# A change to a kernel

A Trainium2 kernel in raw Bass. Each change is traced through the code before it is run; then its result is given, and at the end why.

## The inputs

From the reference program:

~~~python
kernel_name = 'mk_dlrm_tower_d1_rec_r8_b2b877'
~~~

The reference program's inputs, by name, type and shape:

~~~text
dense_ctx: float32 [512, 16]
ids: int32 [512, 32]
tbl_0: float32 [125000, 16]
tbl_1: float32 [1250, 16]
tbl_2: float32 [125000, 16]
tbl_3: float32 [125000, 16]
tbl_4: float32 [1250, 16]
tbl_5: float32 [12500, 16]
tbl_6: float32 [1250, 16]
tbl_7: float32 [1000, 16]
tbl_8: float32 [12500, 16]
tbl_9: float32 [125000, 16]
tbl_10: float32 [1000, 16]
tbl_11: float32 [125000, 16]
tbl_12: float32 [12500, 16]
tbl_13: float32 [1000, 16]
tbl_14: float32 [1000, 16]
tbl_15: float32 [1000, 16]
tbl_16: float32 [1250, 16]
tbl_17: float32 [12500, 16]
tbl_18: float32 [125000, 16]
tbl_19: float32 [1250, 16]
tbl_20: float32 [125000, 16]
tbl_21: float32 [1000, 16]
tbl_22: float32 [1250, 16]
tbl_23: float32 [1000, 16]
tbl_24: float32 [1250, 16]
tbl_25: float32 [1250, 16]
tbl_26: float32 [1250, 16]
tbl_27: float32 [1250, 16]
tbl_28: float32 [12500, 16]
tbl_29: float32 [1000, 16]
tbl_30: float32 [1250, 16]
tbl_31: float32 [1000, 16]
W_top1: float32 [208, 512]
b_top1: float32 [512]
W_top2: float32 [512, 256]
b_top2: float32 [256]
W_top3: float32 [256, 1]
L0_rec_W0: float32 [32, 32, 64]
L0_rec_W1: float32 [32, 64, 64]
L0_rec_W2: float32 [32, 64, 64]
~~~

## The kernel

This version passes the check below.

~~~python
from contextlib import ExitStack
import numpy as np
import concourse.bass as bass
from concourse import mybir
F32 = mybir.dt.float32
I32 = mybir.dt.int32
ALU = mybir.AluOpType
ACT = mybir.ActivationFunctionType
AXIS = mybir.AxisListType
B, M, D, K = 512, 32, 16, 64
SAMPLES = [8, 16, 24] + [32] * 6 + [16]
NP = len(SAMPLES)
START = [sum(SAMPLES[:_p]) for _p in range(NP + 1)]
C = max(SAMPLES) * D
GATHERS = [M * _n // 128 for _n in SAMPLES for _t in range(2)]
GATHERS_BEFORE = [sum(GATHERS[:_k]) for _k in range(2 * NP + 1)]
ROWS = 2 * M
DELTAS = 4
H = 32
H1, H2 = 512, 256
N1, N2 = H1 // 128, H2 // 128
EARLY = NP - 2
EARLY_COLUMNS, LATE = 2 * START[EARLY], 2 * (START[NP] - START[EARLY])
NV = 3
NZP = 3
R0_SLOTS, R1_SLOTS = 3, 3
GATHERED = 4
SPLIT = 1
STAGES = [(0, 0, "all"), (1, 0, "all"), (0, 1, "all"), (2, 0, "all"), (1, 1, "all"), (0, 2, "all"), (2, 1, "form 0"),
          (1, 2, "all"), (0, 3, "all"), (2, 1, "form 1")]
for _p in range(SPLIT + 2, NP):
    STAGES.append((1, _p, "all"))
    if _p + 1 < NP:
        STAGES.append((0, _p + 1, "all"))
    STAGES.append((2, _p - 1, "all"))
STAGES.append((2, NP - 1, "all"))
FORM0 = [(_n, _p) for _n, _p, _part in STAGES if _n > 0 and _part != "form 1"]
FORM1 = [(_n, _p) for _n, _p, _part in STAGES if _part != "form 0"]
GATHERS_FIRST = GATHERS_BEFORE[8]
def pool_chunks(n, p):
    few = {(1, 0): 0, (2, 0): 0, (1, 1): 0, (2, 1): 0, (1, 2): 2, (2, 6): 4, (2, 7): 6, (2, 8): 6, (2, 9): 4}
    return few.get((n, p), 4 if n == 1 else 2)
def form_buffer(n, p):
    return 0 if n == 1 or p == NP - 1 else 1
def form_loads(n, p):
    return NP + 1 if (n, p) == (2, NP - 1) else p + 1
def vector_units(n, p):
    if n == 0:
        return [(0, 0, 0, 4)]
    chunks = pool_chunks(n, p)
    units = [(0, 0, 0, 4), (0, 1, 0, 4), (1, 0, 0, 4 - max(0, chunks - 4))]
    if chunks < 4:
        units.append((1, 1, 0, 4 - chunks))
    return units
def pool_units(n, p):
    if n == 0:
        return []
    chunks = pool_chunks(n, p)
    first = 4 - min(4, chunks)
    units = [(1, s, s + 2) for s in range(first, 4, 2)]
    return units + [(0, s, s + 2) for s in range(4 - max(0, chunks - 4), 4, 2)]
VECTOR_AT, POOL_BEFORE = {}, {}
for _n, _p, _part in STAGES:
    _count = len(vector_units(_n, _p))
    for _k in {"all": range(_count), "form 0": range(2), "form 1": range(2, _count)}[_part]:
        VECTOR_AT[_n, _p, _k] = len(VECTOR_AT)
_w = 0
for _stage in FORM1:
    POOL_BEFORE[_stage] = _w
    _w += len(pool_units(*_stage))
def pool_after_q(stage, q):
    last = [k for k, unit in enumerate(pool_units(*stage)) if unit[0] == q]
    return POOL_BEFORE[stage] + last[-1] + 1 if last else None
def vector_after(stage):
    return VECTOR_AT[stage[0], stage[1], len(vector_units(*stage)) - 1] + 1
def pool_after(stage):
    return POOL_BEFORE[stage] + len(pool_units(*stage))
def selections(n, p):
    return FORM0.index((n, p)) + 1
def build(nc, table, ids, base, w0, w0_mirror, not_twice, w12, select, dense, w_top1, b_top1, w_top2, b_top2, w_top3,
          out):
    x0_dram = nc.dram_tensor("x0_rows", (NP, 2, ROWS * C), F32).ap()
    with ExitStack() as ctx:
        def sb(name, shape, dt=F32):
            return ctx.enter_context(nc.sbuf_tensor(name, shape, dt))
        def sem(name):
            return ctx.enter_context(nc.semaphore(name))
        ids_all = sb("ids_all", [128, GATHERS_BEFORE[-1]], I32)
        table_base = sb("table_base", [128, GATHERS_BEFORE[-1]], I32)
        row_index = sb("row_index", [128, GATHERS_BEFORE[-1]], I32)
        gathered_rows = sb("gathered_rows", [128, GATHERED, max(GATHERS), D])
        h_form = sb("h_form", [128, 2, C])
        r0_forms = sb("r0_forms", [128, R0_SLOTS, 2, 4, C])
        r1_forms = sb("r1_forms", [128, R1_SLOTS, 2, 4, C])
        xj1_forms = [sb(f"xj1_forms{k}", [128, 2, C]) for k in range(2)]
        z_vector = sb("z_vector", [128, NV, 2, 4, C])
        z_pool = sb("z_pool", [128, NZP, 2, 2, C])
        z_square = sb("z_square", [128, 2, C])
        w0_sb = sb("w0_sb", [128, 5, K])
        w0_extra = sb("w0_extra", [128, 4, K])
        fold_mask = sb("fold_mask", [128, 1])
        w12_sb = sb("w12_sb", [128, 2, 2, 8, K])
        select_sb = sb("select_sb", [128, 128])
        x_sb = [sb(f"x{n + 1}_sb", [128, C]) for n in range(3)]
        d_sums = sb("d_sums", [128, 3, B // 2])
        w_top1_sb = sb("w_top1_sb", [128, 2, H1])
        w_top2_sb = sb("w_top2_sb", [128, N1, H2])
        w_top3_sb = sb("w_top3_sb", [128, N2])
        b_top1_sb = sb("b_top1_sb", [128, N1])
        b_top2_sb = sb("b_top2_sb", [128, N2])
        spare = r0_forms[:, (NP - 3) % R0_SLOTS].rearrange("p t s c -> p (t s c)")
        spare_at = [0]
        def from_spare(columns):
            at = spare_at[0]
            spare_at[0] += columns
            return spare[:, at:at + columns]
        top_in = from_spare(2 * B).rearrange("p (f t c) -> p f t c", f=2, t=2)
        hidden1 = from_spare(N1 * EARLY_COLUMNS).rearrange("p (k c) -> p k c", k=N1)
        hidden2 = from_spare(N2 * EARLY_COLUMNS).rearrange("p (k c) -> p k c", k=N2)
        late1 = from_spare(N1 * LATE).rearrange("p (k c) -> p k c", k=N1)
        late2 = from_spare(N2 * LATE).rearrange("p (k c) -> p k c", k=N2)
        y_sb = h_form[0:1, 0].rearrange("o (t b) -> o t b", t=2)
        left = ctx.enter_context(nc.psum_tensor("left", [128, 2, 2, C], F32))
        result = [ctx.enter_context(nc.psum_tensor(f"result{n}", [128, C], F32)) for n in range(3)]
        y_psum = ctx.enter_context(nc.psum_tensor("y_psum", [128, B], F32))
        early_banks = [y_psum, result[0]]
        late1_psum = [left[:, t, 0, 0:2 * LATE].rearrange("p (k c) -> p k c", c=LATE) for t in range(2)]
        late2_psum = [left[:, t, 1] for t in range(2)]
        late3_psum = result[1]
        ids_loaded = sem("ids_loaded")
        w0_loaded = sem("w0_loaded")
        w12_loaded = sem("w12_loaded")
        select_loaded = sem("select_loaded")
        top_loaded = sem("top_loaded")
        w0_folded = sem("w0_folded")
        index_ready = sem("index_ready")
        rows_gathered = [[sem(f"rows_gathered_p{p}_t{t}") for t in range(2)] for p in range(NP)]
        x0_stored = [[sem(f"x0_stored_p{p}_t{t}") for t in range(2)] for p in range(NP)]
        h_loaded = [sem(f"h_loaded_t{t}") for t in range(2)]
        r0_loaded = [[sem(f"r0_loaded_{k}_t{t}") for t in range(2)] for k in range(R0_SLOTS)]
        r1_loaded = [[sem(f"r1_loaded_{k}_t{t}") for t in range(2)] for k in range(R1_SLOTS)]
        xj1_loaded = [[sem(f"xj1_loaded{k}_t{t}") for t in range(2)] for k in range(2)]
        selected = sem("selected")
        left_copied = sem("left_copied")
        z_vector_ready = sem("z_vector_ready")
        z_vector_used = sem("z_vector_used")
        z_pool_ready = sem("z_pool_ready")
        z_pool_used = sem("z_pool_used")
        z_square_ready = sem("z_square_ready")
        z_square_used = sem("z_square_used")
        x_ready = [sem(f"x{n + 1}_ready") for n in range(3)]
        x_summed = [sem(f"x{n + 1}_summed") for n in range(3)]
        early_in_ready = sem("early_in_ready")
        early_summed = sem("early_summed")
        early_ready = sem("early_ready")
        late_in_ready = sem("late_in_ready")
        late1_summed = sem("late1_summed")
        late2_summed = sem("late2_summed")
        late3_summed = sem("late3_summed")
        late1_by_scalar = sem("late1_by_scalar")
        late1_by_vector = sem("late1_by_vector")
        late2_by_scalar = sem("late2_by_scalar")
        late2_by_vector = sem("late2_by_vector")
        y_ready = sem("y_ready")
        y_stored = sem("y_stored")
        block = ctx.enter_context(nc.Block())
        def columns(p):
            return SAMPLES[p] * D
        def r_form(q, p, t):
            forms = r0_forms[:, p % R0_SLOTS, t] if q == 0 else r1_forms[:, p % R1_SLOTS, t]
            return forms.rearrange("p s c -> p (s c)")[:, 0:4 * columns(p)].rearrange("p (s c) -> p s c", s=4)
        def x0_rows(p, t):
            return x0_dram[p, t, 0:ROWS * columns(p)].rearrange("(r c) -> r c", r=ROWS)
        def left_copies(stage, t):
            return 2 * FORM1.index(stage) + t + 1
        @block.sync
        def _(sp):
            def store_x0(p, t):
                gathers = GATHERS[2 * p + t]
                sp.wait_ge(rows_gathered[p][t], 16 * gathers)
                for copy in range(2):
                    rows = x0_dram[p, t, M * copy * columns(p):M * (copy + 1) * columns(p)]
                    sp.dma_start(rows.rearrange("(g r d) -> r g d", r=128, d=D),
                                 gathered_rows[:, (2 * p + t) % GATHERED, 0:gathers]
                                 ).then_inc(x0_stored[p][t], 16)
            def load_h(p, t):
                sp.wait_ge(x0_stored[p][t], 32)
                if p > 0:
                    sp.wait_ge(left_copied, left_copies((0, p - 1), t))
                    sp.wait_ge(z_square_ready, 2 * (p - 1) + t + 1)
                sp.dma_start(h_form[:, t, 0:columns(p)],
                             x0_rows(p, t)[0:H].unsqueeze(1).broadcast_to([H, DELTAS, columns(p)])
                             ).then_inc(h_loaded[t], 16)
            def rotated(p, t, q):
                rows, width = x0_dram[p, t], columns(p)
                return bass.AP(tensor=rows.tensor, offset=rows.offset + (16 * q + 1) * width,
                               ap=[[width, H], [4 * width, DELTAS], [1, 4 * width]])
            def load_r0(p, t):
                if p >= R0_SLOTS:
                    sp.wait_ge(z_vector_ready, 2 * vector_after((2, p - R0_SLOTS)))
                    for n in (1, 2):
                        if pool_after_q((n, p - R0_SLOTS), 0):
                            sp.wait_ge(z_pool_ready, 2 * pool_after_q((n, p - R0_SLOTS), 0))
                sp.dma_start(r_form(0, p, t).rearrange("p s c -> p (s c)"), rotated(p, t, 0)
                             ).then_inc(r0_loaded[p % R0_SLOTS][t], 16)
            def load_r1(p, t):
                if p >= R1_SLOTS:
                    sp.wait_ge(z_vector_ready, 2 * vector_after((2, p - R1_SLOTS)))
                    sp.wait_ge(z_pool_ready, 2 * pool_after((2, p - R1_SLOTS)))
                sp.dma_start(r_form(1, p, t).rearrange("p s c -> p (s c)"), rotated(p, t, 1)
                             ).then_inc(r1_loaded[p % R1_SLOTS][t], 16)
            sp.dma_start(ids_all[:], ids).then_inc(ids_loaded, 16)
            store_x0(0, 0)
            load_h(0, 0)
            store_x0(0, 1)
            load_r0(0, 0)
            load_h(0, 1)
            load_r0(0, 1)
            for t in range(2):
                load_r1(0, t)
            for p in range(1, NP):
                for t in range(2):
                    store_x0(p, t)
                for t in range(2):
                    load_h(p, t)
                for t in range(2):
                    load_r0(p, t)
                for t in range(2):
                    load_r1(p, t)
            for k, samples in enumerate((slice(0, START[EARLY]), slice(START[EARLY], B // 2))):
                sp.wait_ge(y_ready, k + 1)
                sp.dma_start(out.rearrange("(t b) o -> o t b", t=2)[:, :, samples], y_sb[:, :, samples]
                             ).then_inc(y_stored, 16)
            sp.wait_ge(y_stored, 32)
        @block.gpsimd
        def _(pool):
            rows = [(half, g) for half in range(2 * NP) for g in range(GATHERS[half])]
            def gather(first, end):
                for half, g in rows[first:end]:
                    p, t = divmod(half, 2)
                    if half >= GATHERED and g == 0:
                        before = divmod(half - GATHERED, 2)
                        pool.wait_ge(x0_stored[before[0]][before[1]], 32)
                    at = GATHERS_BEFORE[half] + g
                    nc.gpsimd.indirect_dma_start(
                        gathered_rows[:, half % GATHERED, g], None, table,
                        bass.IndirectOffsetOnAxis(ap=row_index[:, at:at + 1], axis=0)
                    ).then_inc(rows_gathered[p][t], 16)
            def products(n, p):
                for k, (q, s0, s1) in enumerate(pool_units(n, p)):
                    unit = POOL_BEFORE[n, p] + k
                    for t in range(2):
                        if k == 0:
                            pool.wait_ge(r1_loaded[p % R1_SLOTS][t], 16 * (p // R1_SLOTS + 1))
                            pool.wait_ge(r0_loaded[p % R0_SLOTS][t], 16 * (p // R0_SLOTS + 1))
                            pool.wait_ge(xj1_loaded[form_buffer(n, p)][t], 16 * form_loads(n, p))
                        if unit >= NZP and t == 0:
                            pool.wait_ge(z_pool_used, unit - NZP + 1)
                        nc.gpsimd.tensor_tensor(
                            z_pool[:, unit % NZP, t, :, 0:columns(p)], r_form(q, p, t)[:, s0:s1],
                            xj1_forms[form_buffer(n, p)][:, t, 0:columns(p)].unsqueeze(1).broadcast_to(
                                [128, s1 - s0, columns(p)]), ALU.mult
                        ).then_inc(z_pool_ready, 1)
            pool.wait_ge(ids_loaded, 32)
            nc.gpsimd.tensor_tensor(row_index[:], ids_all[:], table_base[:], ALU.add).then_inc(index_ready, 1)
            pool.wait_ge(index_ready, 1)
            gather(0, GATHERS_BEFORE[4])
            first = GATHERS_BEFORE[4]
            pool.wait_ge(selected, selections(1, 0))
            gather(first, first + 4)
            pool.wait_ge(z_vector_used, VECTOR_AT[1, 0, 1] + 1)
            gather(first + 4, first + 8)
            pool.wait_ge(selected, selections(2, 0))
            gather(first + 8, first + 12)
            pool.wait_ge(z_vector_used, VECTOR_AT[0, 1, 0] + 1)
            gather(first + 12, first + 16)
            pool.wait_ge(selected, selections(1, 1))
            gather(first + 16, first + 20)
            pool.wait_ge(z_vector_used, VECTOR_AT[1, 1, 1] + 1)
            gather(first + 20, first + 24)
            pool.wait_ge(selected, selections(2, 1))
            gather(first + 24, first + 28)
            first = GATHERS_FIRST
            for n, p in FORM1:
                if pool_units(n, p):
                    products(n, p)
                    gather(first, first + 8)
                    first += 8
        @block.scalar
        def _(act):
            def left_free(stage, t):
                at = FORM1.index(stage)
                if at > 0:
                    act.wait_ge(z_vector_ready, 2 * vector_after(FORM1[at - 1]) - 1 + t)
            def copy_h(p):
                for t in range(2):
                    act.wait_ge(h_loaded[t], 16 * (p + 1))
                    left_free((0, p), t)
                    h_rows = h_form[:, t, 0:columns(p)]
                    nc.scalar.activation(left[:, t, 1, 0:columns(p)], h_rows, ACT.Copy).then_inc(left_copied, 1)
                    if p > 0:
                        act.wait_ge(z_square_used, p)
                    nc.scalar.activation(z_square[:, t, 0:columns(p)], h_rows, ACT.Square).then_inc(z_square_ready, 1)
            def copy_xj1(n, p):
                for t in range(2):
                    act.wait_ge(xj1_loaded[form_buffer(n, p)][t], 16 * form_loads(n, p))
                    left_free((n, p), t)
                    nc.scalar.activation(left[:, t, 1, 0:columns(p)],
                                         xj1_forms[form_buffer(n, p)][:, t, 0:columns(p)], ACT.Copy
                                         ).then_inc(left_copied, 1)
            def relu(n, p):
                if n == 0:
                    act.wait_ge(z_square_used, p + 1)
                else:
                    act.wait_ge(z_vector_used, vector_after((n, p)))
                if p > 0:
                    act.wait_ge(x_summed[n], p)
                    if n < 2:
                        act.wait_ge(selected, selections(n + 1, p - 1))
                        for t in range(2):
                            act.wait_ge(xj1_loaded[n][t], 16 * p)
                nc.scalar.activation(x_sb[n][:, 0:columns(p)], result[n][:, 0:columns(p)], ACT.Relu).then_inc(x_ready[n], 1)
            def load_xj1(n, p):
                act.wait_ge(x_ready[n - 1], p + 1)
                buffer = form_buffer(n, p)
                if form_loads(n, p) > 1:
                    before = (1, NP - 1) if (n, p) == (2, NP - 1) else (n, p - 1)
                    act.wait_ge(left_copied, left_copies(before, 1))
                    act.wait_ge(z_pool_ready, 2 * pool_after(before))
                for t in range(2):
                    rows = x_sb[n - 1][K * t + H:K * t + K, 0:columns(p)]
                    act.dma_start(xj1_forms[buffer][:, t, 0:columns(p)],
                                  rows.unsqueeze(1).broadcast_to([H, DELTAS, columns(p)])
                                  ).then_inc(xj1_loaded[buffer][t], 16)
            def top_block(n, t, pairs, ready):
                samples = slice(START[pairs[0]], START[pairs[1]])
                nc.scalar.activation(top_in[K * (n % 2):K * (n % 2) + K, n // 2, t, samples],
                                     d_sums[K * t:K * t + K, n, samples], ACT.Copy).then_inc(ready, 1)
            def y_out(pairs, bank):
                first, end = START[pairs[0]], START[pairs[1]]
                nc.scalar.activation(y_sb[:, :, first:end],
                                     bank[0:1, 0:2 * (end - first)].rearrange("o (t b) -> o t b", t=2),
                                     ACT.Copy).then_inc(y_ready, 1)
            def early_inputs():
                for n in range(3):
                    act.wait_ge(x_summed[n], EARLY)
                    for t in range(2):
                        top_block(n, t, (0, EARLY), early_in_ready)
            def early(k):
                act.wait_ge(early_summed, k + 1)
                bank = early_banks[k % 2]
                if k < N1:
                    nc.scalar.activation(hidden1[:, k], bank[:, 0:EARLY_COLUMNS], ACT.Relu,
                                         bias=b_top1_sb[:, k:k + 1]).then_inc(early_ready, 1)
                elif k < N1 + N2:
                    nc.scalar.activation(hidden2[:, k - N1], bank[:, 0:EARLY_COLUMNS], ACT.Relu,
                                         bias=b_top2_sb[:, k - N1:k - N1 + 1]).then_inc(early_ready, 1)
                else:
                    y_out((0, EARLY), bank)
            act.dma_start(table_base[:], base).then_inc(ids_loaded, 16)
            act.dma_start(w0_sb[:], w0).then_inc(w0_loaded, 16)
            act.dma_start(w0_extra[:], w0_mirror).then_inc(w0_loaded, 16)
            act.dma_start(fold_mask[:], not_twice).then_inc(w0_loaded, 16)
            act.dma_start(select_sb[:], select).then_inc(select_loaded, 16)
            act.dma_start(w12_sb[:], w12).then_inc(w12_loaded, 16)
            def load_top():
                act.dma_start(w_top1_sb[:, 0], w_top1[0:128]).then_inc(top_loaded, 16)
                act.dma_start(w_top1_sb[0:K + D, 1], w_top1[128:128 + K + D]).then_inc(top_loaded, 16)
                act.dma_start(w_top2_sb[:], w_top2).then_inc(top_loaded, 16)
                act.dma_start(w_top3_sb[:], w_top3).then_inc(top_loaded, 16)
                act.dma_start(b_top1_sb[:], b_top1).then_inc(top_loaded, 16)
                act.dma_start(b_top2_sb[:], b_top2).then_inc(top_loaded, 16)
            copy_h(0)
            relu(0, 0)
            load_xj1(1, 0)
            copy_xj1(1, 0)
            copy_h(1)
            relu(1, 0)
            load_xj1(2, 0)
            copy_xj1(2, 0)
            relu(0, 1)
            load_xj1(1, 1)
            copy_xj1(1, 1)
            relu(2, 0)
            copy_h(2)
            relu(1, 1)
            load_xj1(2, 1)
            relu(0, 2)
            load_xj1(1, 2)
            copy_xj1(1, 2)
            copy_h(3)
            relu(1, 2)
            copy_xj1(2, 1)
            relu(0, 3)
            load_xj1(1, 3)
            load_xj1(2, 2)
            relu(2, 1)
            for p in range(SPLIT + 2, NP - 1):
                copy_xj1(1, p)
                copy_h(p + 1)
                relu(1, p)
                if p == SPLIT + 2:
                    load_top()
                copy_xj1(2, p - 1)
                relu(0, p + 1)
                load_xj1(1, p + 1)
                relu(2, p - 1)
                load_xj1(2, p)
            last = NP - 1
            copy_xj1(1, last)
            act.wait_ge(z_vector_ready, 2 * vector_after((2, EARLY - 1)))
            act.wait_ge(z_pool_ready, 2 * pool_after((2, EARLY - 1)))
            act.dma_start(top_in[K:K + D, 1], dense).then_inc(top_loaded, 16)
            early_inputs()
            copy_xj1(2, last - 1)
            relu(1, last)
            load_xj1(2, last)
            act.wait_ge(top_loaded, 16 * 7)
            for k in range(N1):
                early(k)
            copy_xj1(2, last)
            for n in range(2):
                act.wait_ge(x_summed[n], NP)
                for t in range(2):
                    top_block(n, t, (EARLY, NP), late_in_ready)
            relu(2, last - 1)
            for k in range(N1, N1 + N2 + 1):
                early(k)
            relu(2, last)
            act.wait_ge(x_summed[2], NP)
            top_block(2, 0, (EARLY, NP), late_in_ready)
            act.wait_ge(late1_summed, 1)
            for k in range(N1 // 2):
                nc.scalar.activation(late1[:, k], late1_psum[0][:, k], ACT.Relu,
                                     bias=b_top1_sb[:, k:k + 1]).then_inc(late1_by_scalar, 1)
            act.wait_ge(late2_summed, 1)
            nc.scalar.activation(late2[:, 0], late2_psum[0][:, 0:LATE], ACT.Relu,
                                 bias=b_top2_sb[:, 0:1]).then_inc(late2_by_scalar, 1)
            act.wait_ge(late3_summed, 1)
            y_out((EARLY, NP), late3_psum)
        @block.vector
        def _(dve):
            def sum_d(n, p):
                dve.wait_ge(x_ready[n], p + 1)
                nc.vector.tensor_reduce(d_sums[:, n, START[p]:START[p + 1]],
                                        x_sb[n][:, 0:columns(p)].rearrange("p (b d) -> p b d", d=D),
                                        AXIS.X, ALU.add).then_inc(x_summed[n], 1)
            def products(n, p, k):
                j, q, s0, s1 = vector_units(n, p)[k]
                unit = VECTOR_AT[n, p, k]
                bank = 1 if n == 0 else j
                for t in range(2):
                    if n == 0:
                        dve.wait_ge(r0_loaded[p % R0_SLOTS][t], 16 * (p // R0_SLOTS + 1))
                    if n == 1 and k == 1:
                        dve.wait_ge(r1_loaded[p % R1_SLOTS][t], 16 * (p // R1_SLOTS + 1))
                    if bank == 1:
                        dve.wait_ge(left_copied, left_copies((n, p), t))
                    elif k == 0:
                        dve.wait_ge(selected, selections(n, p))
                    if unit >= NV and t == 0:
                        dve.wait_ge(z_vector_used, unit - NV + 1)
                    nc.vector.tensor_tensor(
                        z_vector[:, unit % NV, t, 0:s1 - s0, 0:columns(p)],
                        left[:, t, bank, 0:columns(p)].unsqueeze(1).broadcast_to([128, s1 - s0, columns(p)]),
                        r_form(q, p, t)[:, s0:s1], ALU.mult).then_inc(z_vector_ready, 1)
            dve.wait_ge(w0_loaded, 48)
            nc.vector.tensor_tensor(w0_sb[:, 0:3], w0_sb[:, 0:3], w0_extra[:, 0:3], ALU.add).then_inc(w0_folded, 1)
            nc.vector.scalar_tensor_tensor(w0_sb[:, 3], w0_extra[:, 3], fold_mask[:, 0:1], w0_sb[:, 3],
                                           ALU.mult, ALU.add).then_inc(w0_folded, 1)
            def all_products(n, p, sums=()):
                for k in range(len(vector_units(n, p))):
                    products(n, p, k)
                    if k == 1:
                        for of in sums:
                            sum_d(*of)
            products(0, 0, 0)
            all_products(1, 0, [(0, 0)])
            products(0, 1, 0)
            all_products(2, 0, [(1, 0)])
            all_products(1, 1, [(0, 1), (2, 0)])
            products(0, 2, 0)
            products(2, 1, 0)
            products(2, 1, 1)
            all_products(1, 2, [(0, 2), (1, 1)])
            products(0, 3, 0)
            for k in range(2, len(vector_units(2, 1))):
                products(2, 1, k)
            for p in range(SPLIT + 2, NP):
                sums = [(0, p)]
                if p == SPLIT + 2:
                    sums.append((1, p - 1))
                if p == NP - 1:
                    sums.append((2, p - 2))
                all_products(1, p, sums)
                if p + 1 < NP:
                    products(0, p + 1, 0)
                    sum_d(2, p - 2)
                all_products(2, p - 1, [(1, p)])
            for k in range(len(vector_units(2, NP - 1))):
                products(2, NP - 1, k)
                if k == 1:
                    sum_d(2, NP - 2)
            sum_d(2, NP - 1)
            dve.wait_ge(x_summed[2], NP)
            nc.vector.tensor_copy(top_in[0:K, 1, 1, START[EARLY]:START[NP]],
                                  d_sums[K:2 * K, 2, START[EARLY]:START[NP]]).then_inc(late_in_ready, 1)
            dve.wait_ge(late1_summed, 2)
            for k in range(N1 // 2, N1):
                nc.vector.tensor_scalar(late1[:, k], late1_psum[1][:, k - N1 // 2], b_top1_sb[:, k:k + 1], 0.0,
                                        ALU.add, ALU.max).then_inc(late1_by_vector, 1)
            dve.wait_ge(late2_summed, 2)
            nc.vector.tensor_scalar(late2[:, 1], late2_psum[1][:, 0:LATE], b_top2_sb[:, 1:2], 0.0,
                                    ALU.add, ALU.max).then_inc(late2_by_vector, 1)
        @block.tensor
        def _(pe):
            def side_by_side(n, p, weights, z, first, last):
                for t in range(2):
                    done = nc.tensor.matmul(result[n][K * t:K * t + K, 0:columns(p)], weights, z[:, t, 0:columns(p)],
                                            start=first, stop=last)
                return done
            def vector_unit(n, p, k, last=False):
                j, q, s0, s1 = vector_units(n, p)[k]
                unit = VECTOR_AT[n, p, k]
                pe.wait_ge(z_vector_ready, 2 * unit + 2)
                if k == 0 and p > 0:
                    pe.wait_ge(x_ready[n], p)
                for s in range(s0, s1):
                    weights = w0_sb[:, s] if n == 0 else w12_sb[:, n - 1, j, 4 * q + s]
                    done = side_by_side(n, p, weights, z_vector[:, unit % NV, :, s - s0], k == 0 and s == s0,
                                        last and s == s1 - 1)
                done.then_inc(z_vector_used, 1)
            def pool_part(n, p):
                for k, (q, s0, s1) in enumerate(pool_units(n, p)):
                    unit = POOL_BEFORE[n, p] + k
                    pe.wait_ge(z_pool_ready, 2 * unit + 2)
                    for s in range(s0, s1):
                        done = side_by_side(n, p, w12_sb[:, n - 1, 1, 4 * q + s], z_pool[:, unit % NZP, :, s - s0],
                                            False, False)
                    done.then_inc(z_pool_used, 1)
            def squares(p):
                pe.wait_ge(z_square_ready, 2 * p + 2)
                side_by_side(0, p, w0_sb[:, 4], z_square, False, True).then_inc(z_square_used, 1)
            def select(n, p):
                pe.wait_ge(x_ready[n - 1], p + 1)
                if selections(n, p) > 1:
                    before = FORM0[selections(n, p) - 2]
                    pe.wait_ge(z_vector_ready, 2 * VECTOR_AT[before[0], before[1], 1] + 2)
                for t in range(2):
                    done = nc.tensor.matmul(left[:, t, 0, 0:columns(p)], select_sb[K * t:K * t + K],
                                            x_sb[n - 1][K * t:K * t + K, 0:columns(p)], start=True, stop=True)
                done.then_inc(selected, 1)
            def early(k):
                if k == 0:
                    pe.wait_ge(top_loaded, 16 * 7)
                    pe.wait_ge(early_in_ready, 6)
                if k == 1:
                    pe.wait_ge(x_ready[0], NP)
                if k >= 2:
                    pe.wait_ge(early_ready, k - 1)
                bank = early_banks[k % 2]
                if k < N1:
                    for half, rows in enumerate((128, K + D)):
                        done = nc.tensor.matmul(
                            bank[:, 0:EARLY_COLUMNS], w_top1_sb[0:rows, half, 128 * k:128 * k + 128],
                            top_in[0:rows, half, :, 0:START[EARLY]], start=half == 0, stop=half == 1)
                elif k < N1 + N2:
                    pe.wait_ge(early_ready, N1)
                    for n in range(N1):
                        done = nc.tensor.matmul(
                            bank[:, 0:EARLY_COLUMNS], w_top2_sb[:, n, 128 * (k - N1):128 * (k - N1) + 128],
                            hidden1[:, n], start=n == 0, stop=n == N1 - 1)
                else:
                    pe.wait_ge(early_ready, N1 + N2)
                    for n in range(N2):
                        done = nc.tensor.matmul(bank[0:1, 0:EARLY_COLUMNS], w_top3_sb[:, n:n + 1],
                                                hidden2[:, n], start=n == 0, stop=n == N2 - 1)
                done.then_inc(early_summed, 1)
            def layer(n, p, after={}):
                units = len(vector_units(n, p))
                for k in range(units):
                    if k == 2:
                        pool_part(n, p)
                        for step in after.get("pool", ()):
                            step()
                    vector_unit(n, p, k, k == units - 1)
                    for step in after.get(k, ()):
                        step()
            pe.wait_ge(w0_loaded, 48)
            pe.wait_ge(w0_folded, 2)
            vector_unit(0, 0, 0)
            squares(0)
            pe.wait_ge(select_loaded, 16)
            select(1, 0)
            pe.wait_ge(w12_loaded, 16)
            layer(1, 0)
            select(2, 0)
            vector_unit(0, 1, 0)
            squares(1)
            layer(2, 0, {1: [lambda: select(1, 1)]})
            layer(1, 1)
            select(2, 1)
            vector_unit(0, 2, 0)
            squares(2)
            vector_unit(2, 1, 0)
            vector_unit(2, 1, 1)
            select(1, 2)
            layer(1, 2)
            vector_unit(0, 3, 0)
            squares(3)
            for k in range(2, len(vector_units(2, 1))):
                vector_unit(2, 1, k, k == len(vector_units(2, 1)) - 1)
                if k == 2:
                    select(1, 3)
            for p in range(SPLIT + 2, NP - 1):
                layer(1, p, {1: [lambda: select(2, p - 1)]})
                vector_unit(0, p + 1, 0)
                squares(p + 1)
                layer(2, p - 1, {1: [lambda: select(1, p + 1)]})
            last = NP - 1
            layer(1, last, {1: [lambda: select(2, last - 1)]})
            early(0)
            layer(2, last - 1, {0: [lambda: early(1)], 1: [lambda: select(2, last), lambda: early(2)],
                                "pool": [lambda: early(3)]})
            layer(2, last, {0: [lambda: early(N1)], 1: [lambda: early(N1 + 1)], "pool": [lambda: early(N1 + N2)]})
            pe.wait_ge(late_in_ready, 6)
            pe.wait_ge(z_vector_ready, 2 * vector_after((2, last)))
            for k in range(N1):
                for half, rows in enumerate((128, K + D)):
                    done = nc.tensor.matmul(
                        late1_psum[k // 2][:, k % 2], w_top1_sb[0:rows, half, 128 * k:128 * k + 128],
                        top_in[0:rows, half, :, START[EARLY]:START[NP]], start=half == 0, stop=half == 1)
                if k % 2:
                    done.then_inc(late1_summed, 1)
            for m in range(N2):
                for k in range(N1):
                    if k < N1 // 2:
                        pe.wait_ge(late1_by_scalar, k + 1)
                    else:
                        pe.wait_ge(late1_by_vector, k - N1 // 2 + 1)
                    done = nc.tensor.matmul(late2_psum[m][:, 0:LATE], w_top2_sb[:, k, 128 * m:128 * m + 128],
                                            late1[:, k], start=k == 0, stop=k == N1 - 1)
                done.then_inc(late2_summed, 1)
            pe.wait_ge(late2_by_scalar, 1)
            nc.tensor.matmul(late3_psum[0:1, 0:LATE], w_top3_sb[:, 0:1], late2[:, 0], start=True, stop=False)
            pe.wait_ge(late2_by_vector, 1)
            nc.tensor.matmul(late3_psum[0:1, 0:LATE], w_top3_sb[:, 1:2], late2[:, 1],
                             start=False, stop=True).then_inc(late3_summed, 1)
def kernel(**inputs):
    import concourse.bacc as bacc
    from concourse.bass_utils import run_bass_kernel_spmd
    a = {name: np.asarray(x) for name, x in inputs.items()}
    tables = [a[f"tbl_{m}"] for m in range(M)]
    starts = np.cumsum([0] + [t.shape[0] for t in tables[:-1]]).astype(np.int32)
    ids, base = [], []
    for p in range(NP):
        for t in range(2):
            first, gathers = B // 2 * t + START[p], GATHERS[2 * p + t]
            rows = a["ids"][first:first + SAMPLES[p]].T.reshape(gathers, 128)
            ids.append(rows.T)
            base.append(np.repeat(starts, SAMPLES[p]).reshape(gathers, 128).T)
    ids, base = np.concatenate(ids, axis=1), np.concatenate(base, axis=1)
    h, d = np.arange(128) // DELTAS, np.arange(128) % DELTAS
    q, s = np.arange(8) // 4, np.arange(8) % 4
    m = (h[:, None] + 16 * q + 4 * d[:, None] + s + 1) % M
    w0 = a["L0_rec_W0"]
    plain, mirror = w0[m[:, 0:4], h[:, None]], w0[h[:, None], m[:, 0:4]]
    squares = np.zeros((128, 1, K), w0.dtype)
    squares[0::DELTAS, 0] = w0[np.arange(M), np.arange(M)]
    not_twice = (d != DELTAS - 1).astype(np.float32).reshape(128, 1)
    w12 = np.stack([np.stack([w[m, H * j + h[:, None]] for j in range(2)], axis=1)
                    for w in (a["L0_rec_W1"], a["L0_rec_W2"])], axis=1)
    select = np.tile((np.arange(K)[:, None] == h).astype(np.float32), (2, 1))
    dense = a["dense_ctx"].reshape(2, B // 2, D).transpose(2, 0, 1)
    arrays = {
        "table": np.concatenate(tables, axis=0), "ids": ids, "base": base,
        "w0": np.concatenate([plain, squares], axis=1), "w0_mirror": mirror, "not_twice": not_twice,
        "w12": w12, "select": select, "dense": dense,
        "w_top1": a["W_top1"], "b_top1": a["b_top1"].reshape(N1, 128).T,
        "w_top2": a["W_top2"].reshape(N1, 128, H2).transpose(1, 0, 2),
        "b_top2": a["b_top2"].reshape(N2, 128).T,
        "w_top3": a["W_top3"].reshape(N2, 128).T,
    }
    arrays = {name: np.ascontiguousarray(x) for name, x in arrays.items()}
    nc = bacc.Bacc("TRN2", target_bir_lowering=False, num_devices=1, dynamic_dma_scratch_size=8192)
    ins = [nc.dram_tensor(name, x.shape, mybir.dt.from_np(x.dtype), kind="ExternalInput").ap()
           for name, x in arrays.items()]
    out = nc.dram_tensor("y", (B, 1), F32, kind="ExternalOutput").ap()
    build(nc, *ins, out)
    return run_bass_kernel_spmd(nc, [arrays], core_ids=[0]).results[0]["y"]
~~~

## The check

Each version is built for the chip and then run in the instruction-level simulator with its race detector on. The run must end, and the outputs must be finite and agree with the reference within bounds. A version can fail by a data race, a semaphore race, a deadlock, NaN or inf, wrong values, a read of memory that it has not written, or a refusal by the build. The simulator fills memory that was never written with NaN and refuses most reads of bytes that still belong to an earlier tile.

## Change 1, to the kernel above

~~~diff
--- before.py
+++ after.py
@@ -586,20 +586,28 @@
                     vector_unit(n, p, k, k == units - 1)
                     for step in after.get(k, ()):
                         step()
+            def busy(count, bank=y_psum):
+                for _ in range(count):
+                    nc.tensor.matmul(bank[0:K, 0:4 * K], w0_sb[:, 0], w12_sb[:, 0, 0, 0:4], start=True, stop=True)
             pe.wait_ge(w0_loaded, 48)
             pe.wait_ge(w0_folded, 2)
+            pe.wait_ge(w12_loaded, 16)
+            pe.wait_ge(x0_stored[0][1], 32)
+            busy(5)
             vector_unit(0, 0, 0)
             squares(0)
             pe.wait_ge(select_loaded, 16)
             select(1, 0)
-            pe.wait_ge(w12_loaded, 16)
+            busy(2)
             layer(1, 0)
             select(2, 0)
+            busy(4)
             vector_unit(0, 1, 0)
             squares(1)
             layer(2, 0, {1: [lambda: select(1, 1)]})
             layer(1, 1)
             select(2, 1)
+            busy(4)
             vector_unit(0, 2, 0)
             squares(2)
             vector_unit(2, 1, 0)
@@ -623,6 +631,7 @@
             layer(2, last - 1, {0: [lambda: early(1)], 1: [lambda: select(2, last), lambda: early(2)],
                                 "pool": [lambda: early(3)]})
             layer(2, last, {0: [lambda: early(N1)], 1: [lambda: early(N1 + 1)], "pool": [lambda: early(N1 + N2)]})
+            busy(3, result[0])
             pe.wait_ge(late_in_ready, 6)
             pe.wait_ge(z_vector_ready, 2 * vector_after((2, last)))
             for k in range(N1):
~~~

### Trace

1. Hunks in order.
 - Hunk 1a defines `busy(count, bank=y_psum)`: `count` matmuls into `bank[0:K, 0:4 * K]`, stationary `w0_sb[:, 0]`, moving `w12_sb[:, 0, 0, 0:4]`, `start=True, stop=True`, no increment.
 - Hunk 1b adds the waits `w12_loaded` 16 and `x0_stored[0][1]` 32, then `busy(5)`, before `vector_unit(0, 0, 0)`.
 - Hunk 1c removes `pe.wait_ge(w12_loaded, 16)` before `layer(1, 0)` and puts `busy(2)` there.
 - Hunk 1d adds `busy(4)` after `select(2, 0)` and after `select(2, 1)`.
 - Hunk 2 adds `busy(3, result[0])` between `layer(2, last, ...)` and the late matmuls.

2. Operands. `w0_sb[:, 0]` is [128, 64], so the output has 64 partitions. `w12_sb[:, 0, 0, 0:4]` is [128, 4, 64], which is 256 columns against `0:4 * K` = 256. A 2-D output with a 3-D moving operand also occurs in `early`, with `top_in[0:rows, half, :, ...]`; the element counts agree here too. 256 fp32 columns are 1 KiB, inside one 2 KiB bank. The output starts at partition 0, and both inputs are SBUF fp32. Legal.

3. Who writes these operands before the first read? `w0_sb` is filled by DMA (`w0_loaded` 48 covers all three DMAs on it) and slots 0 to 2 are rewritten by Vector with `w0_folded`. The PE waits for `w0_folded` 2 before the first `busy`. `w12_sb` is filled whole by `act.dma_start(w12_sb[:], w12)`, and `pe.wait_ge(w12_loaded, 16)` precedes `busy(5)`. Neither tensor is written again. Moving that wait earlier on the same queue also covers `layer(1, 0)`, which lost its own copy.

4. Can the new waits stall for ever? The scalar queue issues the w12 DMA before `copy_h(0)`, behind other plain DMAs with no wait on the PE. For `x0_stored[0][1]`, SP runs `store_x0(0, 0)`, `load_h(0, 0)`, `store_x0(0, 1)`. For p=0, `load_h` waits only for `x0_stored[0][0]` 32. `store_x0(0, 1)` waits for `rows_gathered[0][1]` 16*2 = 32, fed by `gather(0, GATHERS_BEFORE[4])`; halves 0 to 3 fail `half >= GATHERED`, and Pool's earlier waits are on `ids_loaded` and `index_ready`. Nothing in that chain needs the PE.

5. Could the 32 be ambiguous? `x0_stored[0][1]` gets exactly two increments of 16, from `for copy in range(2)`. Only the total meets 32, and nothing clears it. The extra waiter disturbs neither SP nor Pool, since a wait does not consume the count.

6. Is `y_psum` free during the early busy calls? `left` takes four banks (2*2*512 fp32), the three results one each, `y_psum` one: eight. Other accesses to `y_psum` are `early` with even k only. `early(0)` comes much later on the PE, and its ACT reader waits for `early_summed` 1. Matmuls start and complete in program order, as the Trainium skill says on the TensorE page, so the last busy write lands before `early(0)` with `start=True` replaces it.

7. Do the start flags damage an open group? `first_mm` clears bits only in the output's bank over the quadrants written (the Trainium skill, PSUM). Early busy calls touch the `y_psum` bank, where no group is open; open sums in `result[n]` are in other banks.

8. The last call, into `result[0]`, has readers on ACT: `relu(0, p)` and `early(k)` for k = 1, 3, 5. Is the k=5 read finished? `early(N1 + 1)` runs after unit 1 of `layer(2, last)`. `pool_chunks(2, 9)` = 4 gives units (0,0), (0,1) and (1,0), so there are three, k == 2 is reached, and the "pool" step runs `early(6)`. That waits for `early_ready` 5 and then `pe.wait_ge(early_ready, N1 + N2)` = 6. Increments come from ACT's `early(0)` to `early(5)`, one each; six means the k=5 read of `result[0]` is complete. The relu reads ended at `x_ready[0]` NP, waited on in `early(1)`.

9. Does anything use `result[0]` afterwards? `early(6)` uses `early_banks[0]`, that is `y_psum`; its ACT read is therefore not in the bank being overwritten. `late3_psum` is `result[1]`, the others lie in `left`. The sum for `squares(9)` was closed and read before `early(1)`. The overwritten values have no reader.

10. Neighbours: no busy matmul sits between a matmul and its `then_inc`, and existing increments keep their counts. `layer`, `select` and `early` keep order, so no semaphore threshold shifts. Values on the output path stay as before.

11. Weighing: legality, initialisation, waits and banks all close. The riskiest new access is the write to `result[0]` against ACT's `early(5)` read, closed by `pe.wait_ge(early_ready, N1 + N2)`. The forecast is a pass, with the added matmuls serving only to keep the PE active.

Verdict before the run: it passes the check (chance of passing: 95 in 100).

### Result

The version passed the check. It also gave the right result on a Trainium2 chip.

## Why change 1 passed

A near version failed with a data race:

~~~text
PsumBankConflict: PSUM bank conflict (core 0): Activation READ(y_psum) and the earlier PE WRITE(y_psum) both use PSUM bank 7, partitions 0-31, and nothing orders them: the earlier instruction is PE instruction #815 and engine Activation is only synchronized with PE instructions through #805.
Prior Instruction I-2857 :  PE Matmult out=[dt.float32@y_psum_set:[[512, 64], [1, 256]]] in=[dt.float32@w12_sb_set:[[2048, 128], [1, 256]], dt.float32@w0_sb_set:[[320, 128], [1, 64]]] start_tensor_calc=True stop_tensor_calc=True tile_size=(128, 64) tile_position=(0, 0) 
[cut]
~~~

From that version to this one:

~~~diff
--- before.py
+++ after.py
@@ -587,7 +587,7 @@
                     for step in after.get(k, ()):
                         step()
-            def busy(count):
+            def busy(count, bank=y_psum):
                 for _ in range(count):
-                    nc.tensor.matmul(y_psum[0:K, 0:4 * K], w0_sb[:, 0], w12_sb[:, 0, 0, 0:4], start=True, stop=True)
+                    nc.tensor.matmul(bank[0:K, 0:4 * K], w0_sb[:, 0], w12_sb[:, 0, 0, 0:4], start=True, stop=True)
             pe.wait_ge(w0_loaded, 48)
             pe.wait_ge(w0_folded, 2)
@@ -632,5 +632,5 @@
                                 "pool": [lambda: early(3)]})
             layer(2, last, {0: [lambda: early(N1)], 1: [lambda: early(N1 + 1)], "pool": [lambda: early(N1 + N2)]})
-            busy(3)
+            busy(3, result[0])
             pe.wait_ge(late_in_ready, 6)
             pe.wait_ge(z_vector_ready, 2 * vector_after((2, last)))
~~~

The place most easily broken is the last call, `busy(3, result[0])`. Just before it, `early(6)` sums into `y_psum`, since `early_banks[6 % 2]` is `y_psum`. Activation then reads that bank in `y_out((0, EARLY), bank)`. No PE wait between `early(6)` and this call covers the read, because it raises only `y_ready`; the first that does, `pe.wait_ge(late_in_ready, 6)`, comes after the call, and needs Activation's `top_block(2, 0, (EARLY, NP), late_in_ready)`, queued behind that read.

The near version wrote `y_psum` there. Its message names a PE write whose shapes are those of `busy` and an Activation read of `y_psum`, both in bank 7, with Activation synchronized only through PE #805 against #815. The message does not print the reader's instruction. It is likely the `y_out` of `early(6)`, as the earlier even reads are awaited through `early_ready`.

`result[0]` is safe by the code. Its last reader is Activation's `early(5)`, and `early(6)` on the PE first runs `pe.wait_ge(early_ready, N1 + N2)`, which is 6 and needs the increments of `early(0)` to `early(5)`. Nothing later uses that bank. The deciding rule, from the message and the PSUM page, is that two engines may not touch one bank and quadrant unordered. The page gives the chip's penalty as `PSUM_COLLISION` or wrong data. The near version on a chip: not run.

The trace in hindsight. The forecast was right. Steps 8 and 9 decided it: they ordered the `result[0]` write behind the k=5 read and noticed that the read of `early(6)` lies in `y_psum`.

Step 3 is incomplete in "slots 0 to 2 are rewritten by Vector": `scalar_tensor_tensor` also rewrites `w0_sb[:, 3]`, so slots 0 to 3 are. Its wait for `w0_folded` 2 covers both instructions, so the conclusion stands.

The pass supports the closings on the new waits, operands and banks. The separate chip run gave the right result. No step rested on left-out lines.

To carry over. When filler matmuls are added to a PE queue, find the last reader of the bank they overwrite on another engine, and the PE wait that proves that read complete. Here a read that raised only `y_ready` was not awaited by the PE before the filler.
